# A change to a kernel

A Trainium2 kernel in raw Bass. Each change is traced through the code before it is run; then its result is given, and at the end why.

## The inputs

From the reference program:

~~~python
kernel_name = 'mk_flamingo_gated_d1_seqx_r2_4460f4'
~~~

The reference program's inputs, by name, type and shape:

~~~text
x: float32 [4, 1024, 512]
ctx_1024: float32 [4, 1024, 512]
g_xattn: float32 [1]
g_ffn: float32 [1]
L0_ffn_w_gate: float32 [1536, 512]
L0_ffn_w_up: float32 [1536, 512]
L0_ffn_w_down: float32 [512, 1536]
~~~

## The kernel

This version passes the check below.

~~~python
from contextlib import ExitStack
import concourse.bass as bass
import numpy as np
from concourse import mybir
ALU = mybir.AluOpType
ACT = mybir.ActivationFunctionType
AX = mybir.AxisListType
F32 = mybir.dt.float32
F32R = mybir.dt.float32r
F16 = mybir.dt.float16
I16 = mybir.dt.int16
U16 = mybir.dt.uint16
RMAX = bass.bass_isa.ReduceOp.max
B, T, H, NH, HD, I = 4, 1024, 512, 16, 32, 1536
N = B * T
NT = N // 128
OT = I // 128
CC = H // 128
NCH = N // 512
MAGIC = 12582912.0
QMAX = 32767.0
SCALE = float(np.float32(1.0) / np.sqrt(np.float32(HD)))
NQ = B * NH // 4
NHALF = 2 * NQ
LEAD = 3
class Program:
    def __init__(self, nc, ctx):
        self.nc, self.ctx = nc, ctx
        self.q = {e: [] for e in ("pe", "act", "dve", "pool", "sp")}
        self.sems, self.count = {}, {}
        self.seen = {e: {} for e in self.q}
    def sem(self, name):
        if name not in self.sems:
            self.sems[name] = self.ctx.enter_context(self.nc.semaphore(name))
            self.count[name] = 0
        return self.sems[name]
    def wait(self, eng, waits):
        for t in waits:
            if t is None:
                continue
            name, value = t
            if self.seen[eng].get(name, 0) >= value:
                continue
            self.seen[eng][name] = value
            s = self.sems[name]
            self.q[eng].append(lambda e, s=s, value=value: e.wait_ge(s, value))
    def op(self, eng, fn, waits, sig=True):
        self.wait(eng, waits)
        if not sig:
            self.q[eng].append(fn)
            return None
        name = "s_" + eng
        s = self.sem(name)
        self.count[name] += 1
        self.q[eng].append(lambda e: fn(e).then_inc(s, 1))
        return (name, self.count[name])
    def dma(self, key, out, in_, *waits, eng="sp"):
        self.wait(eng, waits)
        s = self.sem("d_" + key)
        self.count["d_" + key] += 16
        self.q[eng].append(lambda e: e.dma_start(out, in_).then_inc(s, 16))
        return ("d_" + key, self.count["d_" + key])
    def barrier(self):
        now = [(n, v) for n, v in self.count.items()]
        for e in self.q:
            self.wait(e, now)
    def mm(self, o, l, r, start, stop, *w, sig=False, skip=False):
        return self.op("pe", lambda e: e.matmul(o, l, r, start=start, stop=stop, skip_group_check=skip), w, sig)
    def tr(self, o, i, ident, *w, sig=False):
        return self.op("pe", lambda e: e.transpose(o, i, ident), w, sig)
    def act(self, o, i, f, *w, scale=1.0, bias=0.0):
        return self.op("act", lambda e: e.activation(o, i, f, bias=bias, scale=scale), w)
    def tt(self, eng, o, a, b, op, *w, sig=True):
        return self.op(eng, lambda e: e.tensor_tensor(o, a, b, op), w, sig)
    def ts(self, eng, o, a, s1, s2, op0, op1, *w, sig=True):
        if op1 is None:
            return self.op(eng, lambda e: e.tensor_scalar(o, a, s1, None, op0), w, sig)
        return self.op(eng, lambda e: e.tensor_scalar(o, a, s1, s2, op0, op1), w, sig)
    def stt(self, o, a, s, b, op0, op1, *w):
        return self.op("dve", lambda e: e.scalar_tensor_tensor(o, a, s, b, op0, op1), w)
    def maxabs(self, o, i, *w):
        return self.op("dve", lambda e: e.tensor_reduce(o, i, AX.X, ALU.max, apply_absolute_value=True), w)
    def rowmax(self, o, i, *w):
        return self.op("dve", lambda e: e.tensor_reduce(o, i, AX.X, ALU.max), w)
    def rowmin(self, o, i, *w):
        return self.op("dve", lambda e: e.tensor_reduce(o, i, AX.X, ALU.min), w)
    def product_max(self, o, a, b, acc, *w):
        return self.op("dve", lambda e: e.tensor_tensor_reduce(out=o, in0=a, in1=b, scale=1.0, scalar=0.0, op0=ALU.mult,
                                                               op1=ALU.max, accum_out=acc), w)
    def recip(self, o, i, *w):
        return self.op("dve", lambda e: e.reciprocal(o, i), w)
    def copy(self, eng, o, i, *w):
        return self.op(eng, lambda e: e.tensor_copy(o, i), w)
    def fill(self, eng, o, v, *w):
        return self.op(eng, lambda e: e.memset(o, v), w)
class Arena:
    def __init__(self, nc):
        self.nc, self.at, self.end = nc, (nc.sbuf_base + 63) // 64 * 64, nc.sbuf_usable_end // 64 * 64
    def __call__(self, name, shape, dt):
        size = int(np.prod(shape[1:])) * {F32: 4, F32R: 4, F16: 2, I16: 2, U16: 2}[dt]
        t = self.nc.alloc_sbuf_tensor_at(name, shape, dt, offset=self.at)
        self.at += (size + 63) // 64 * 64
        assert self.at <= self.end, (name, self.at, self.end)
        return t
def flamingo_block_kernel(nc, x, ctx_in, gx, gf, wg, wu, wd, cos_d, sin_d, id_d, bias_d, out):
    with ExitStack() as ctx:
        P = Program(nc, ctx)
        A = Arena(nc)
        build(nc, ctx, P, A, x, ctx_in, gx, gf, wg, wu, wd, cos_d, sin_d, id_d, bias_d, out)
        block = ctx.enter_context(nc.Block())
        @block.sync
        def _(e):
            for f in P.q["sp"]:
                f(e)
        @block.tensor
        def _(e):
            for f in P.q["pe"]:
                f(e)
        @block.vector
        def _(e):
            for f in P.q["dve"]:
                f(e)
        @block.scalar
        def _(e):
            for f in P.q["act"]:
                f(e)
        @block.gpsimd
        def _(e):
            for f in P.q["pool"]:
                f(e)
def build(nc, ctx, P, A, x, ctx_in, gx, gf, wg, wu, wd, cos_d, sin_d, id_d, bias_d, out):
    x2_d = nc.dram_tensor("x2_scratch", (N, H), F32).ap()
    gate_d = nc.dram_tensor("gate_scratch", (OT, 128, N), F32).ap()
    up_d = nc.dram_tensor("up_scratch", (OT, 128, N), F32).ap()
    wt_d = [[nc.dram_tensor(f"wt{m}{j}_scratch", (128, OT, H), F16).ap() for j in range(2)] for m in range(3)]
    xr = x.rearrange("b (i p) c -> b p i c", p=128)
    cr = ctx_in.rearrange("b (i p) c -> b p i c", p=128)
    x_rows = x.rearrange("b t c -> (b t) c")
    out_rows = out.rearrange("b t c -> (b t) c")
    x2r = x2_d.rearrange("(b i p) c -> b p i c", b=B, p=128)
    quad = [ctx.enter_context(nc.psum_tensor(f"quad{i}", [128, 1024], F32)) for i in range(4)]
    slotb = [quad[i // 2][:, 512 * (i % 2):512 * (i % 2) + 512] for i in range(4)]
    score = [quad[2][:, 0:512], quad[2][:, 512:1024]]
    num, den = quad[3][:, 0:512], quad[3][:, 512:1024]
    ident = A("ident", [128, 128], F32)
    gg = A("gg", [128, 2], F32)
    tg = A("tg", [128, 2], F32)
    half = A("half", [128, 8], F32)
    mv1 = A("mv1", [128, NT, 2], F32)
    mv2 = A("mv2", [128, NT, 2], F32)
    rs1 = A("rs1", [128, NT], F32)
    rs2 = A("rs2", [128, NT], F32)
    nwt = [A(f"nwt{i}", [128, 8], F32) for i in range(4)]
    ymax = A("ymax", [128, NT], F32)
    red = [A(f"red{i}", [128, 1], F32) for i in range(12)]
    qs = A("qs", [128, 24], F32)
    wmx = A("wmx", [128, 12], F32)
    mxt = A("mxt", [128, 48], F32)
    mxg = A("mxg", [128, 48], F32)
    start_of_phase = A.at
    t_id = P.dma("id", ident[:, :], id_d)
    P.dma("g", gg[:, 0:1], gx.rearrange("(a n) -> a n", a=1).to_broadcast([128, 1]))
    t_g = P.dma("g", gg[:, 1:2], gf.rearrange("(a n) -> a n", a=1).to_broadcast([128, 1]))
    t_tg = P.act(tg[:, :], gg[:, :], ACT.Tanh, t_g)
    t_half = P.fill("pool", half[:, :], -0.5)
    NXL, NWL, NWQ, NP = 4, 3, 2, 4
    cos = A("cos", [128, 8, HD], F32)
    sin = A("sin", [128, 8, HD], F32)
    biasr = A("biasr", [32, T], F32R)
    ones = A("ones", [128, HD], F32)
    xg = [A(f"xg{i}", [128, 8, 128], F32) for i in range(3)]
    cg = [A(f"cg{i}", [128, 8, 128], F32) for i in range(3)]
    xn = A("xn", [128, 8, 128], F32)
    t1 = [A(f"t1{i}", [128, 8, 128], F32) for i in range(2)]
    t2 = A("t2", [128, 8, 128], F32)
    hi = [A(f"hi{i}", [128, T], F32R) for i in range(2)]
    lo = [A(f"lo{i}", [128, T], F32R) for i in range(2)]
    QA = [A(f"QA{i}", [128, 2 * T], F32R) for i in range(4)]
    KA = [A(f"KA{i}", [128, 2 * T], F32R) for i in range(4)]
    Pb = [A(f"P{i}", [128, 4, 512], F32) for i in range(NP)]
    Ps = [A(f"Ps{i}", [128, 4, 512], F32) for i in range(2)]
    numT = A("numT", [128, 512], F32)
    denT = A("denT", [128, 512], F32)
    rdn = [A(f"rdn{i}", [128, 4, 4], F32) for i in range(2)]
    x2s = [A(f"x2s{i}", [128, 8, 128], F32) for i in range(2)]
    cm = [A(f"cm{i}", [128, 2, 16], F32) for i in range(2)]
    crow = [A(f"crow{i}", [16, 128], F32R) for i in range(2)]
    st1 = [A(f"st1{i}", [128, 6], F32) for i in range(2)]
    st2 = A("st2", [128, 8, 4, 6], F32)
    rmx = A("rmx", [128, 8, 4], F32)
    rmn = A("rmn", [128, 8, 4], F32)
    ya = [A(f"ya{i}", [128, 8], F32) for i in range(4)]
    wsc = A("wsc", [128, 12 * 16], F32)
    wrc = A("wrc", [128, 12 * 16], F32)
    x_and_w = A.at
    xl = [A(f"xl{i}", [128, H], F32) for i in range(NXL)]
    A.at = x_and_w
    wl = [A(f"wl{i}", [128, 512], F32) for i in range(NWL)]
    wq = [A(f"wq{i}", [128, 512], F32) for i in range(NWQ)]
    wh = [[A(f"wh{i}{j}", [128, 512], F16) for j in range(2)] for i in range(2)]
    end_of_attention = A.at
    P.dma("cs", cos[:, :, :], cos_d)
    t_cs = P.dma("cs", sin[:, :, :], sin_d)
    t_ones = P.fill("pool", ones[:, :], 1.0)
    slot_free = [None] * 4
    slot_at = [0]
    def slot():
        k = slot_at[0] % 4
        slot_at[0] += 1
        return k, slotb[k]
    rstd_done = [None]
    def rstd(mv, rs, a, last):
        s = slice(8 * a, 8 * a + 8)
        t = P.ts("dve", nwt[0][:, :], mv[:, s, 1], 1e-5, None, ALU.add, None, last, rstd_done[0])
        t0 = P.tt("pool", nwt[1][:, :], nwt[0][:, :], half[:, :], ALU.pow, t, t_half)
        t = P.tt("dve", nwt[2][:, :], nwt[1][:, :], nwt[1][:, :], ALU.mult, t0)
        t = P.tt("dve", nwt[3][:, :], nwt[2][:, :], nwt[0][:, :], ALU.mult, t)
        t = P.ts("dve", nwt[2][:, :], nwt[3][:, :], -0.5, 1.5, ALU.mult, ALU.add, t)
        t = P.tt("dve", rs[:, s], nwt[1][:, :], nwt[2][:, :], ALU.mult, t)
        rstd_done[0] = t
        return t
    xl_free = [None] * NXL
    st_free = [None, None]
    t_rs1 = [None] * B
    t_xl = {}
    def ln1_steps(first, last):
        a, z = 8 * first, 8 * last
        for n in range(a, z + 2):
            if n < z:
                k = n % NXL
                t_xl[n] = P.dma(f"xl{k}", xl[k][:, :], x_rows[128 * n:128 * n + 128, :], xl_free[k])
            if n >= a + 2:
                m = n - 2
                t = P.op("dve", lambda e, m=m: e.bn_stats(st1[m % 2][:, :], xl[m % NXL][:, :]), [t_xl[m], st_free[m % 2]])
                xl_free[m % NXL] = t
                st_free[m % 2] = P.op("dve", lambda e, m=m: e.bn_aggr(mv1[:, m, :], st1[m % 2][:, :]), [t])
                if m % 8 == 7:
                    t_rs1[m // 8] = rstd(mv1, rs1, m // 8, st_free[m % 2])
            yield
    wl_free = [None] * NWL
    wq_free = [None] * NWQ
    wh_free = [[None] * 2, [None] * 2]
    sc_free = [None]
    t_w = [[None] * 4 for _ in range(3)]
    n_w = [0]
    def w_tile(m, k):
        if m < 2:
            return (wg, wu)[m][128 * k:128 * k + 128, :]
        return wd[128 * (k // 3):128 * (k // 3) + 128, 512 * (k % 3):512 * (k % 3) + 512]
    def weight_steps(m):
        loaded, scaled = {}, {}
        def load(k):
            j = n_w[0] % NWL
            n_w[0] += 1
            loaded[k] = (j, P.dma(f"wl{j}", wl[j][:, :], w_tile(m, k), wl_free[j], eng="act"))
        def rounded(k):
            j, t = loaded[k]
            c = k % NWQ
            blk = wl[j][:, :].rearrange("p (b e) -> p b e", e=32)
            rb = wrc[:, 16 * k:16 * k + 16].unsqueeze(2).to_broadcast([128, 16, 32])
            sb = wsc[:, 16 * k:16 * k + 16].unsqueeze(2).to_broadcast([128, 16, 32])
            t = P.tt("dve", blk, blk, rb, ALU.mult, t, t_rc)
            t = P.ts("dve", wl[j][:, :], wl[j][:, :], MAGIC, MAGIC, ALU.add, ALU.subtract, t)
            t = P.tt("pool", wq[c][:, :].rearrange("p (b e) -> p b e", e=32), blk, sb, ALU.mult, t, t_sc, wq_free[c])
            wl_free[j] = t
            scaled[k] = t
            sc_free[0] = t
        def rest(n, h, s, ps, th):
            tl = P.tt("dve", wh[h][1][:, :], ps[:, 0:512], wh[h][0][:, :], ALU.subtract, th, wh_free[h][1])
            slot_free[s] = tl
            for i, tw in ((0, th), (1, tl)):
                if m < 2:
                    dst, src = wt_d[m][i][:, n, :], wh[h][i][:, :]
                else:
                    ct, pc = n // 3, n % 3
                    dst = wt_d[m][i][:, 4 * pc:4 * pc + 4, 128 * ct:128 * ct + 128]
                    src = wh[h][i][:, :].rearrange("p (a n) -> p a n", a=4)
                wh_free[h][i] = P.dma(f"wh{h}{i}", dst, src, tw)
            t_w[m] = wh_free[0] + wh_free[1]
        for k in range(14):
            if k < 12:
                load(k)
            if k >= 2:
                j, t = loaded[k - 2]
                t = P.maxabs(wsc[:, 16 * (k - 2):16 * (k - 2) + 16], wl[j][:, :].rearrange("p (b e) -> p b e", e=32), t, sc_free[0])
                wl_free[j] = t
            yield
        t = P.ts("dve", wsc[:, :], wsc[:, :], 1.0 / 7.0, 1e-12, ALU.mult, ALU.max, t)
        t_rc = P.recip(wrc[:, :], wsc[:, :], t, sc_free[0])
        t_mx = P.rowmax(wmx[:, 4 * m:4 * m + 1], wsc[:, :], t)
        yield
        t_mx = P.op("pool", lambda e: e.partition_all_reduce(wmx[:, 4 * m + 1:4 * m + 2], wmx[:, 4 * m:4 * m + 1], 128, RMAX), [t_mx])
        load(0)
        yield
        load(1)
        yield
        t = P.ts("dve", wmx[:, 4 * m + 2:4 * m + 3], wmx[:, 4 * m + 1:4 * m + 2], 1.0 / 256.0, None, ALU.mult, None, t_mx)
        t = P.recip(wmx[:, 4 * m + 3:4 * m + 4], wmx[:, 4 * m + 2:4 * m + 3], t)
        t_sc = P.ts("dve", wsc[:, :], wsc[:, :], wmx[:, 4 * m + 3:4 * m + 4], None, ALU.mult, None, t)
        for k in range(14):
            if k + 2 < 12:
                load(k + 2)
            late = []
            if k >= 2:
                n = k - 2
                c, h = n % NWQ, n % 2
                s, ps = slot()
                for a in range(4):
                    tp = P.tr(ps[:, 128 * a:128 * a + 128], wq[c][:, 128 * a:128 * a + 128], ident[:, :],
                              scaled[n], slot_free[s], t_id, sig=a == 3)
                wq_free[c] = tp
                th = P.act(wh[h][0][:, :], ps[:, 0:512], ACT.Copy, tp, wh_free[h][0])
                late.append(lambda: rest(n, h, s, ps, th))
            if k < 12:
                late.append(lambda: rounded(k))
            yield lambda: [f() for f in late]
    t_load = [None] * NQ
    xg_free = [None] * 3
    cg_free = [None] * 3
    t_rope = [[None, None] for _ in range(NQ)]
    xn_free = [None]
    t1_free = [None, None]
    t2_free = [None]
    hi_free = [None, None]
    def load_quad(p):
        b, g, k = p // 4, p % 4, p % 3
        c = slice(128 * g, 128 * g + 128)
        tb = P.dma(f"cg{k}", cg[k][:, :, :], cr[b, :, :, c], cg_free[k])
        ta = P.dma(f"xg{k}", xg[k][:, :, :], xr[b, :, :, c], xg_free[k])
        t_load[p] = (ta, tb)
    def normalize(p):
        b, k = p // 4, p % 3
        for i in range(8):
            n = 8 * b + i
            t = P.ts("dve", xn[:, i, :], xg[k][:, i, :], mv1[:, n, 0:1], rs1[:, n:n + 1], ALU.subtract, ALU.mult,
                     t_load[p][0], t_rs1[b], xn_free[0])
        return t
    def rope(p, w, ts_):
        src = cg[p % 3] if w else xn
        v = src[:, :, :].rearrange("p i (h d) -> p i h d", d=HD)
        o1 = t1[w][:, :, :].rearrange("p i (h d) -> p i h d", d=HD)
        o2 = t2[:, :, :].rearrange("p i (h d) -> p i h d", d=HD)
        cb = cos[:, :, :].unsqueeze(2).to_broadcast([128, 8, 4, HD])
        sb = sin[:, :, :].unsqueeze(2).to_broadcast([128, 8, 4, HD])
        ta = P.tt("pool", o1, v, cb, ALU.mult, ts_, t_cs, t1_free[w])
        yield
        P.tt("pool", o2[:, :, :, 0:16], v[:, :, :, 16:32], sb[:, :, :, 0:16], ALU.mult, t2_free[0])
        tb = P.tt("pool", o2[:, :, :, 16:32], v[:, :, :, 0:16], sb[:, :, :, 16:32], ALU.mult)
        yield
        t = P.tt("pool", t1[w][:, :, :], t1[w][:, :, :], t2[:, :, :], ALU.add, ta, tb)
        t2_free[0] = t
        if w == 0:
            xn_free[0] = tb
        t_rope[p][w] = t
        yield
    t_hl = [[None, None] for _ in range(NQ)]
    def transposed(p, w, half):
        s, ps = slot()
        for i in range(4):
            tp = P.tr(ps[:, 128 * i:128 * i + 128], t1[w][:, 4 * half + i, :], ident[:, :], t_rope[p][w], slot_free[s], t_id, sig=i == 3)
        if half:
            t1_free[w] = tp
        c = slice(512 * half, 512 * half + 512)
        th = P.act(hi[w][:, c], ps, ACT.Copy, tp, hi_free[w])
        def later():
            slot_free[s] = tl = P.tt("dve", lo[w][:, c], ps, hi[w][:, c], ALU.subtract, th, hi_free[w])
            t_hl[p][w] = (th, tl)
        return later
    buf_free = [None] * 4
    t_stack = [[None, None] for _ in range(NQ)]
    def stack(p):
        (qh, ql), (kh, kl) = t_hl[p]
        for j in range(2):
            k = 2 * (p % 2) + j
            h0 = 4 * (p % 4) + 2 * j
            for a in range(2):
                r = slice(32 * (2 * j + a), 32 * (2 * j + a) + 32)
                c = slice(a * T, a * T + T)
                for w, dst, rows in ((0, QA[k], ((hi, qh), (hi, qh), (lo, ql))), (1, KA[k], ((hi, kh), (lo, kl), (hi, kh)))):
                    for n, (src, ts_) in enumerate(rows):
                        P.dma(f"st{k}", dst[32 * n:32 * n + 32, c].bitcast(F32), src[w][r, :].bitcast(F32), ts_, buf_free[k])
            for i in range(2):
                t = P.dma(f"st{k}", KA[k][96 + i:97 + i, :].bitcast(F32).rearrange("a (h t) -> a h t", h=2),
                          biasr[16 * i + h0:16 * i + h0 + 2, :].bitcast(F32), t_bias, *t_aux[k])
            t_stack[p][j] = t
        for w in range(2):
            hi_free[w] = t_stack[p][1]
    cm_free = [None, None]
    crow_free = [None, None]
    t_max = [None] * NHALF
    t_c = [None] * NHALF
    def max_step(H, n):
        p, qc, c, h, qt = H // 2, H % 2, n % 2, n // 2 % 4, n // 8
        j, a = h // 2, h % 2
        k = 2 * (p % 2) + j
        q0 = a * T + 512 * qc + 128 * qt
        sl, ps = slot()
        tp = P.mm(ps, QA[k][0:98, q0:q0 + 128], KA[k][0:98, a * T + 512 * c:a * T + 512 * c + 512], True, True,
                  slot_free[sl], t_stack[p][j], *t_aux[k], sig=True)
        t = P.rowmax(cm[H % 2][:, c, 4 * h + qt:4 * h + qt + 1], ps, tp, cm_free[H % 2])
        slot_free[sl] = t
        if n == 31:
            t = P.tt("dve", cm[H % 2][:, 0, :], cm[H % 2][:, 0, :], cm[H % 2][:, 1, :], ALU.max, t)
        t_max[H] = t
    def row_of_maxima(H):
        p, qc, k = H // 2, H % 2, H % 2
        sl, ps = slot()
        tp = P.mm(ps[0:16, 0:128], cm[k][:, 0, :], ident[:, :], True, True, slot_free[sl], t_max[H], t_id, sig=True)
        cm_free[k] = tp
        t = P.act(crow[k][:, :], ps[0:16, 0:128], ACT.Copy, tp, crow_free[k], scale=-1.0)
        slot_free[sl] = t
        for j in range(2):
            u = 2 * (p % 2) + j
            for a in range(2):
                q0 = a * T + 512 * qc
                t_c[H] = P.dma(f"crow{k}", QA[u][98:99, q0:q0 + 512].bitcast(F32).rearrange("a (n q) -> a n q", q=128),
                               crow[k][8 * j + 4 * a:8 * j + 4 * a + 4, :].bitcast(F32), t, t_max[H])
        crow_free[k] = t_c[H]
    S_free = [None, None]
    P_free = [()] * NP
    n_step = [0]
    t_sum = {}
    Ps_free = [None, None]
    def scores(H, kt, h, pb):
        p, qc, j, a = H // 2, H % 2, h // 2, h % 2
        k = 2 * (p % 2) + j
        tp = P.mm(score[a], KA[k][0:99, a * T + 128 * kt:a * T + 128 * kt + 128],
                  QA[k][0:99, a * T + 512 * qc:a * T + 512 * qc + 512], True, True, S_free[a], t_c[H], sig=True)
        t = P.act(Pb[pb][:, h, :], score[a], ACT.Exp, tp, *P_free[pb], scale=SCALE)
        S_free[a] = t
        if qc == 1 and kt == 7:
            buf_free[k] = tp
        return t
    def pair_sum(H, n, b0, b1, t0, t1_):
        t_sum[(H, n)] = P.tt("pool", Ps[n % 2][:, :, :], Pb[b0][:, :, :], Pb[b1][:, :, :], ALU.add, t0, t1_, Ps_free[n % 2])
        for k in (b0, b1):
            P_free[k] = P_free[k] + (t_sum[(H, n)],)
    num_free, den_free, t_num = [None], [None], [None]
    numT_free, denT_free = [None], [None]
    t_numT, t_denT = {}, {}
    def pv_step(H, kt, pb, te):
        p, qc = H // 2, H % 2
        for h in range(4):
            tp = P.mm(num[32 * h:32 * h + 32, :], cg[p % 3][:, kt, 32 * h:32 * h + 32], Pb[pb][:, h, :], kt == 0, kt == 7,
                      num_free[0], te, t_load[p][1], sig=h == 3)
        P_free[pb] = P_free[pb] + (tp,)
        t_num[0] = tp
    def den_step(H, kt, pb, te):
        p, qc = H // 2, H % 2
        if kt % 2 == 1 and kt > 1:
            n = (kt - 3) // 2
            for h in range(4):
                td = P.mm(den[32 * h:32 * h + 32, :], ones[:, :], Ps[n % 2][:, h, :], n == 0, False,
                          den_free[0], t_sum[(H, n)], t_ones, sig=h == 3)
            Ps_free[n % 2] = td
        if kt >= 6:
            for h in range(4):
                tp = P.mm(den[32 * h:32 * h + 32, :], ones[:, :], Pb[pb][:, h, :], False, kt == 7, sig=h == 3)
            P_free[pb] = (tp,)
        if kt == 7:
            if qc == 1:
                cg_free[p % 3] = tp
            num_free[0] = t_numT[H] = P.act(numT[:, :], num, ACT.Copy, t_num[0], numT_free[0])
            den_free[0] = t_denT[H] = P.act(denT[:, :], den, ACT.Copy, tp, denT_free[0])
    x2s_free = [(), ()]
    rdn_free = [None, None]
    t_x2 = {}
    t_store = [None] * NQ
    t_rdn = [None, None]
    def post_den(H):
        qc = H % 2
        sl, ps = slot()
        for i in range(4):
            tp = P.tr(ps[:, 128 * i:128 * i + 128], denT[:, 128 * i:128 * i + 128], ident[:, :], slot_free[sl], t_denT[H], sig=i == 3)
        denT_free[0] = tp
        def later():
            d = ps.rearrange("p (i c) -> p i c", c=128)
            slot_free[sl] = t = P.recip(rdn[qc][:, :, :], d[:, :, 0::32], tp, rdn_free[qc])
            t_rdn[qc] = P.ts("dve", rdn[qc][:, :, :], rdn[qc][:, :, :], tg[:, 0:1], None, ALU.mult, None, t, t_tg)
        return later
    def post_num(H):
        p, qc = H // 2, H % 2
        b, g, k = p // 4, p % 4, p % 3
        y = x2s[p % 2][:, 4 * qc:4 * qc + 4, :]
        sl, ps = slot()
        for i in range(4):
            tp = P.tr(ps[:, 128 * i:128 * i + 128], numT[:, 128 * i:128 * i + 128], ident[:, :], slot_free[sl], t_numT[H], sig=i == 3)
        numT_free[0] = tp
        def later():
            v = ps.rearrange("p (i h d) -> p i h d", i=4, d=HD)
            t = P.tt("dve", y.rearrange("p i (h d) -> p i h d", d=HD), v,
                     rdn[qc][:, :, :].unsqueeze(3).to_broadcast([128, 4, 4, HD]), ALU.mult, tp, t_rdn[qc], *x2s_free[p % 2])
            slot_free[sl] = t
            rdn_free[qc] = t
            t_x2[H] = P.tt("pool", y, y, xg[k][:, 4 * qc:4 * qc + 4, :], ALU.add, t)
            if qc == 1:
                xg_free[k] = t_x2[H]
                t_store[p] = P.dma(f"x2s{p % 2}", x2r[b, :, :, 128 * g:128 * g + 128], x2s[p % 2][:, :, :], t_x2[H - 1], t_x2[H])
        return later
    st2_free = [None]
    t_st2 = [None]
    def post_stats(p, part):
        g, y = p % 4, x2s[p % 2]
        if part < 2:
            for i in range(4 * part, 4 * part + 4):
                t = P.op("dve", lambda e, i=i: e.bn_stats(st2[:, i, g, :], y[:, i, :]), [t_x2[2 * p], t_x2[2 * p + 1], st2_free[0]])
        elif part == 2:
            t = P.rowmax(rmx[:, :, g], y[:, :, :], t_x2[2 * p + 1], st2_free[0])
        else:
            t = P.rowmin(rmn[:, :, g], y[:, :, :], t_x2[2 * p + 1], st2_free[0])
            x2s_free[p % 2] = (t, t_store[p])
        t_st2[0] = t
    t_ym = [None]
    ya_free = [None]
    def ln2(b):
        s = slice(8 * b, 8 * b + 8)
        for i in range(8):
            t = P.op("dve", lambda e, i=i: e.bn_aggr(mv2[:, 8 * b + i, :], st2[:, i, :, :].rearrange("p g s -> p (g s)")), [t_st2[0]])
        ta = P.rowmax(ya[0][:, :], rmx[:, :, :], t_st2[0], ya_free[0])
        tb = P.rowmin(ya[1][:, :], rmn[:, :, :], t_st2[0])
        st2_free[0] = tb
        tr = rstd(mv2, rs2, b, t)
        t = P.tt("dve", ya[2][:, :], ya[0][:, :], mv2[:, s, 0], ALU.subtract, ta, t)
        t = P.tt("dve", ya[3][:, :], mv2[:, s, 0], ya[1][:, :], ALU.subtract, tb)
        t = P.tt("dve", ya[0][:, :], ya[2][:, :], ya[3][:, :], ALU.max, t)
        t = P.tt("dve", ymax[:, s], ya[0][:, :], rs2[:, s], ALU.mult, t, tr)
        ya_free[0] = t
        t_ym[0] = t
    def side():
        for i in range(NWL):
            wl_free[i] = xl_free[i]
        wq_free[0] = xl_free[NWL]
        for m in range(3):
            yield from weight_steps(m)
    def prepare(p):
        yield from rope(p, 1, t_load[p][1])
        yield from rope(p, 0, normalize(p))
    load_quad(0)
    for _ in rope(0, 1, t_load[0][1]):
        pass
    for _ in ln1_steps(0, 1):
        pass
    for _ in rope(0, 0, normalize(0)):
        pass
    load_quad(1)
    load_quad(2)
    t = P.dma("bias", Pb[NP - 1][0:32, 0:2, :].rearrange("p a n -> p (a n)"), bias_d)
    t_bias = P.copy("dve", biasr[:, :], Pb[NP - 1][0:32, 0:2, :].rearrange("p a n -> p (a n)"), t)
    P_free[NP - 1] = (t_bias,)
    t_aux = []
    for i in range(4):
        t_aux.append([P.fill("dve", QA[i][96:128, :].bitcast(F32), 1.0), P.fill("dve", KA[i][96:128, :].bitcast(F32), 1.0)])
    for i in range(4):
        transposed(0, 1 - i // 2, i % 2)()
    stack(0)
    for _ in prepare(1):
        pass
    jobs = [ln1_steps(1, B), side()]
    def side_step():
        while jobs:
            try:
                return next(jobs[0])
            except StopIteration:
                jobs.pop(0)
    def finish(f):
        if f is not None:
            f()
    prev = None
    pending = []
    for g in range(-8 - LEAD, 8 * NHALF + 10):
        hf, s = g // 8, g % 8
        m = g + 8 + LEAD
        p, qc = hf // 2, hf % 2
        inside = 0 <= hf < NHALF
        if hf >= 0 and qc == 0 and s == 4 and 3 <= p + 2 < NQ:
            load_quad(p + 2)
        if hf >= 0 and qc == 0 and s == 6 and p + 2 < NQ:
            while t_rs1[(p + 2) // 4] is None:
                finish(side_step())
            pending.append(prepare(p + 2))
        if pending and next(pending[0], True):
            pending.pop(0)
        if g == -5:
            for i in range(4):
                transposed(1, 1 - i // 2, i % 2)()
            stack(1)
        if hf >= 0 and qc == 0 and s == 0 and 0 < p < NQ - 1:
            stack(p + 1)
        hm, im = m // 8, m % 8
        maxima = 0 <= hm < NHALF
        if maxima:
            max_step(hm, 4 * im)
        if inside:
            pb = n_step[0] % NP
            n_step[0] += 1
            te = [scores(hf, s, 0, pb), scores(hf, s, 1, pb)]
        if maxima:
            max_step(hm, 4 * im + 1)
        if im == 1 and 1 <= hm <= NHALF:
            row_of_maxima(hm - 1)
        if prev is not None:
            pv_step(*prev)
        if maxima:
            max_step(hm, 4 * im + 2)
        if inside:
            te += [scores(hf, s, 2, pb), scores(hf, s, 3, pb)]
        later = None
        if hf >= 0 and qc == 1 and s >= 4 and p + 2 < NQ:
            later = transposed(p + 2, 1 - (s - 4) // 2, s % 2)
        elif s == 2 and 1 <= hf <= NHALF:
            later = post_den(hf - 1)
        elif s == 3 and 1 <= hf <= NHALF:
            later = post_num(hf - 1)
        elif hf >= 0:
            later = side_step()
        if maxima:
            max_step(hm, 4 * im + 3)
        finish(later)
        if prev is not None:
            den_step(*prev)
        if inside:
            P_free[pb] = ()
            if s in (1, 3, 5):
                pair_sum(hf, s // 2, prev[2], pb, prev[3], te[3])
            prev = (hf, s, pb, te[3])
        else:
            prev = None
        if qc == 0 and 1 <= p <= NQ and s in (4, 5, 6, 7):
            post_stats(p - 1, s - 4)
        if qc == 1 and s == 0 and 1 <= p <= NQ and p % 4 == 0:
            ln2(p // 4 - 1)
    while jobs:
        finish(side_step())
    gq_at = A.end - 2 * OT * N
    gq = nc.alloc_sbuf_tensor_at("gq", [128, OT, N], I16, offset=gq_at)
    Wg = [nc.alloc_sbuf_tensor_at(f"Wg{i}", [128, OT, H], F16, offset=A.end - (2 - i) * 2 * OT * H) for i in range(2)]
    A.at = start_of_phase
    x_hi = A("x_hi", [128, CC, N], F16)
    x_lo = A("x_lo", [128, CC, N], F16)
    NEV, GW = 3, 1024
    ev = [A(f"ev{i}", [128, GW], F32) for i in range(NEV)]
    after_x = A.at
    NXF = 4
    xf = [A(f"xf{i}", [128, H], F32) for i in range(NXF)]
    assert A.at <= gq_at
    n_red, n_qs = [0], [0]
    def scalar():
        k = n_qs[0]
        n_qs[0] += 1
        return qs[:, k:k + 1]
    def global_max(src, *w):
        a, b = red[2 * n_red[0]], red[2 * n_red[0] + 1]
        n_red[0] += 1
        t = P.rowmax(a[:, :], src, *w)
        t = P.op("pool", lambda e: e.partition_all_reduce(b[:, :], a[:, :], 128, RMAX), [t])
        return b, t
    def quant_scale(b, f, t, *w):
        s, r = scalar(), scalar()
        if f is None:
            t = P.ts("dve", s, b[:, :], 1.0 / QMAX, 1e-12, ALU.mult, ALU.max, t)
            t = P.recip(r, s, t)
            return s, r, t
        v, r0 = scalar(), scalar()
        t = P.ts("dve", v, b[:, :], f, 1.0 / QMAX, ALU.mult, ALU.mult, t, *w)
        t = P.ts("dve", s, v, 1e-12, None, ALU.max, None, t)
        t = P.recip(r0, s, t)
        t = P.tt("dve", r, r0, f, ALU.mult, t)
        return s, r, t
    end = [(n, v) for n, v in P.count.items()]
    for i in range(2):
        t_wg = P.dma("Wg", Wg[i][:, :, :], wt_d[0][i], *end)
    b0, t = global_max(ymax[:, :], t_ym[0])
    sx, rx, t_sx = quant_scale(b0, None, t)
    fg = scalar()
    fu = scalar()
    P.tt("dve", fg, sx, wmx[:, 2:3], ALU.mult, t_sx)
    t_f = P.tt("dve", fu, sx, wmx[:, 6:7], ALU.mult)
    xf_free = [None] * NXF
    t_xf = {}
    t_xt = {}
    t_x = [None] * NT
    xq_free = [None, None]
    def load_x(n):
        k = n % NXF
        t_xf[n] = P.dma(f"xf{k}", xf[k][:, :], x2_d[128 * n:128 * n + 128, :], xf_free[k], *end)
    def quant_x(n):
        k = n % NXF
        t = P.ts("dve", xf[k][:, :], xf[k][:, :], mv2[:, n, 0:1], rs2[:, n:n + 1], ALU.subtract, ALU.mult, t_xf[n])
        t_xt[n] = P.ts("dve", xf[k][:, :], xf[k][:, :], rx, MAGIC, ALU.mult, ALU.add, t, t_sx)
    def split_x(n):
        k = n % NXF
        z = n % 2
        ps = quad[3][:, 512 * z:512 * z + 512]
        for a in range(4):
            tp = P.tr(ps[:, 128 * a:128 * a + 128], xf[k][:, 128 * a:128 * a + 128], ident[:, :], t_xt[n], xq_free[z], *end, sig=a == 3)
        xf_free[k] = tp
        src = ps.rearrange("p (a n) -> p a n", a=4)
        c = slice(128 * n, 128 * n + 128)
        th = P.act(x_hi[:, :, c], src, ACT.Copy, tp, bias=-MAGIC)
        tl = P.stt(x_lo[:, :, c], src, MAGIC, x_hi[:, :, c], ALU.subtract, ALU.subtract, th)
        xq_free[z] = tl
        t_x[n] = tl
    q_free = [None] * 4
    ev_free = [()] * NEV
    n_ev = [0]
    def project(W, tw, wslot, ot, cp, dst_d, nq):
        z, e = n_ev[0] % nq, n_ev[0] % NEV
        n_ev[0] += 1
        for h in range(2):
            c0 = 1024 * cp + 512 * h
            mms = [(W[0], x_hi, c) for c in range(CC)] + [(W[0], x_lo, c) for c in range(CC)] + [(W[1], x_hi, c) for c in range(CC)]
            for n, (w_, x_, c) in enumerate(mms):
                tp = P.mm(quad[z][:, 512 * h:512 * h + 512], w_[:, wslot, 128 * c:128 * c + 128], x_[:, c, c0:c0 + 512],
                          n == 0, n == 11, q_free[z], tw, t_x[c0 // 128 + 3], sig=n == 11)
        t = P.act(ev[e][:, :], quad[z][:, :], ACT.Copy, tp, *ev_free[e])
        q_free[z] = t
        m = P.maxabs(mxt[:, 4 * ot + cp:4 * ot + cp + 1], ev[e][:, :], t)
        d = P.dma(f"ev{e}", dst_d[ot, :, 1024 * cp:1024 * cp + 1024], ev[e][:, :], t)
        ev_free[e] = (m, d)
        return tp, m, d
    for n in range(10):
        if n < 8:
            load_x(n)
        if 1 <= n < 9:
            quant_x(n - 1)
        if n >= 2:
            split_x(n - 2)
    t_gd, t_ud = {}, {}
    for cp in range(4):
        for ot in range(OT):
            _, m, t_gd[(ot, cp)] = project(Wg, t_wg, ot, ot, cp, gate_d, 3)
            if cp < 3:
                n = 8 * cp + 8 + ot
                if ot < 8:
                    load_x(n)
                if 1 <= ot < 9:
                    quant_x(n - 1)
                if 2 <= ot < 10:
                    split_x(n - 2)
    q_free[3] = xq_free[1]
    gate_done = m
    bg, t = global_max(mxt[:, :], m)
    sg, rg, t_sg = quant_scale(bg, fg, t, t_f)
    A.at = after_x
    NGT, NSG = 3, 2
    Wu = [[A(f"Wu{i}{j}", [128, 1, H], F16) for j in range(2)] for i in range(2)]
    gt = [A(f"gt{i}", [128, GW], F32) for i in range(NGT)]
    sgm = [A(f"sgm{i}", [128, GW], F32) for i in range(NSG)]
    sgq = [A(f"sgq{i}", [128, GW], U16) for i in range(NSG)]
    gab = A("gab", [128, GW], I16)
    assert A.at <= gq_at, (A.at, gq_at)
    gt_free = [None] * NGT
    sgm_free = [None] * NSG
    sgq_free = [None] * NSG
    gab_free = [None]
    t_gt, t_gq = {}, {}
    f2 = scalar()
    t_f2 = P.ts("dve", f2, sg, 1.0 / 65536.0, None, ALU.mult, None, t_sg)
    def view(n):
        return gq[:, n // 4, GW * (n % 4):GW * (n % 4) + GW]
    def load_gate(n):
        k = n % NGT
        t_gt[n] = P.dma(f"gt{k}", gt[k][:, :], gate_d[n // 4, :, GW * (n % 4):GW * (n % 4) + GW],
                        gt_free[k], t_gd[(n // 4, n % 4)], gate_done)
    def sigmoid(n, *w):
        k = n % NSG
        t = P.act(sgm[k][:, :], view(n), ACT.Sigmoid, t_gq[n], sgm_free[k], t_sg, scale=sg)
        t = P.ts("dve", sgq[k][:, :], sgm[k][:, :], 65536.0, 65535.0, ALU.mult, ALU.min, t, sgq_free[k])
        sgm_free[k] = t
        return t
    def gate_a(n):
        k = n % NSG
        t_gq[n] = P.act(view(n), gt[n % NGT][:, :], ACT.Copy, t_gt[n], t_sg, scale=rg)
        gt_free[n % NGT] = t_gq[n]
        ts_ = sigmoid(n)
        t = P.stt(gab[:, :], view(n), -1.0, view(n), ALU.mult, ALU.max, t_gq[n], gab_free[0])
        t = P.product_max(sgm[k][:, :], gab[:, :], sgq[k][:, :], mxg[:, n:n + 1], t, ts_)
        gab_free[0] = t
        sgm_free[k] = t
        sgq_free[k] = t
        return t
    def gate_b(n, r2, t_r2):
        k = n % NSG
        t = sigmoid(n)
        t = P.stt(view(n), sgq[k][:, :], r2, view(n), ALU.mult, ALU.mult, t, t_r2)
        sgq_free[k] = t
        t_gq[n] = t
    Wu_free = [gate_done, gate_done]
    t_wu = [None, None]
    def load_wu(ot):
        k = ot % 2
        for i in range(2):
            t_wu[k] = P.dma(f"Wu{k}", Wu[k][i][:, 0, :], wt_d[1][i][:, ot, :], Wu_free[k], xf_free[0], xf_free[1], xf_free[2], xf_free[3])
    load_wu(0)
    load_gate(0)
    load_gate(1)
    step = 0
    for ot in range(OT):
        if ot + 1 < OT:
            load_wu(ot + 1)
        for cp in range(4):
            tp, m, t_ud[(ot, cp)] = project(Wu[ot % 2], t_wu[ot % 2], 0, ot, cp, up_d, 4)
            for n in (2 * step, 2 * step + 1):
                if n < 48:
                    if n + 2 < 48:
                        load_gate(n + 2)
                    ta = gate_a(n)
                else:
                    if n == 48:
                        b2, t = global_max(mxg[:, :], ta)
                        s2, r2, t_r2 = quant_scale(b2, f2, t, t_f2)
                    gate_b(n - 48, r2, t_r2)
            step += 1
        Wu_free[ot % 2] = tp
    up_mm = tp
    bu, t = global_max(mxt[:, :], m)
    su, ru, t_su = quant_scale(bu, fu, t, t_f)
    end = [(n, v) for n, v in P.count.items()]
    A.at = start_of_phase
    NUF, NUQ = 4, 2
    Wd = [A(f"Wd{i}", [128, OT, H], F16) for i in range(2)]
    uf = [A(f"uf{i}", [128, GW], F32) for i in range(NUF)]
    uq = [A(f"uq{i}", [128, GW], I16) for i in range(NUQ)]
    pab = [A(f"pab{i}", [128, GW], I16) for i in range(2)]
    pr = A("pr", [128, GW], F32)
    oh = [A(f"oh{i}", [128, OT, 512], F16) for i in range(2)]
    ol_ = [A(f"ol{i}", [128, OT, 512], F16) for i in range(2)]
    oq = [A(f"oq{i}", [128, 512], I16) for i in range(2)]
    NXR = 3
    xr2 = [A(f"xr2{i}", [128, H], F32) for i in range(NXR)]
    assert A.at <= gq_at, (A.at, gq_at)
    uf_free = [None] * NUF
    uq_free = [None] * NUQ
    pab_free = [None] * 2
    t_uf = {}
    n_uf = [0]
    def load_up(key, ot, sl, w):
        k = n_uf[0] % NUF
        n_uf[0] += 1
        t_uf[key] = (k, P.dma(f"uf{k}", uf[k][:, 0:w], up_d[ot, :, sl], uf_free[k], *end))
    def load_product(n):
        load_up(n, n // 4, slice(GW * (n % 4), GW * (n % 4) + GW), GW)
    for n in range(NUF - 1):
        load_product(n)
    for i in range(2):
        t_wd = P.dma("Wd", Wd[i][:, :, :], wt_d[2][i], *end)
    pr_free = None
    for n in range(48):
        if n + NUF - 1 < 48:
            load_product(n + NUF - 1)
        k, t = t_uf[n]
        t = P.act(uq[n % NUQ][:, :], uf[k][:, :], ACT.Abs, t, t_su, uq_free[n % NUQ], *end, scale=ru)
        uf_free[k] = t
        tg_ = P.stt(pab[n % 2][:, :], view(n), -1.0, view(n), ALU.mult, ALU.max, pab_free[n % 2], *end)
        t = P.product_max(pr[:, :], uq[n % NUQ][:, :], pab[n % 2][:, :], mxt[:, n:n + 1], t, tg_)
        uq_free[n % NUQ] = t
        pab_free[n % 2] = t
    o_free = [None] * 2
    oq_free = [None] * 2
    xr_free = [None] * NXR
    t_o, t_xr = {}, {}
    def load_o(ch, ot):
        load_up((ch, ot), ot, slice(512 * ch, 512 * ch + 512), 512)
    todo = [(ch, ot) for ch in range(NCH) for ot in range(OT)]
    for n in range(NUF - 1):
        load_o(*todo[n])
    bo, t = global_max(mxt[:, :], t)
    fo = scalar()
    t_fo = P.tt("dve", fo, s2, su, ALU.mult)
    so, ro, t_so = quant_scale(bo, fo, t, t_fo)
    fin = scalar()
    t_fin = P.ts("dve", fin, so, wmx[:, 10:11], tg[:, 1:2], ALU.mult, ALU.mult, t_so)
    def make_o(n):
        ch, ot = todo[n]
        if n + NUF - 1 < len(todo):
            load_o(*todo[n + NUF - 1])
        k, t = t_uf[(ch, ot)]
        c = ch % 2
        t = P.act(uq[n % NUQ][:, 0:512], uf[k][:, 0:512], ACT.Copy, t, uq_free[n % NUQ], scale=ru)
        uf_free[k] = t
        t = P.stt(oq[n % 2][:, :], uq[n % NUQ][:, 0:512], ro, gq[:, ot, 512 * ch:512 * ch + 512], ALU.mult, ALU.mult, t, t_so, oq_free[n % 2])
        uq_free[n % NUQ] = t
        t = P.act(oh[c][:, ot, :], oq[n % 2][:, :], ACT.Copy, t, o_free[c])
        t = P.tt("dve", ol_[c][:, ot, :], oq[n % 2][:, :], oh[c][:, ot, :], ALU.subtract, t, o_free[c])
        oq_free[n % 2] = t
        t_o[(ch, ot)] = t
    def load_xr(n):
        k = n % NXR
        t_xr[n] = P.dma(f"xr2{k}", xr2[k][:, :], x2_d[128 * n:128 * n + 128, :], xr_free[k], *end)
    d_free = [None] * 8
    def down(ch, i):
        n = 4 * ch + i
        k, z, xb = ch % 2, n % 8, n % NXR
        ps = quad[z // 2][:, 512 * (z % 2):512 * (z % 2) + 512]
        sl = slice(128 * i, 128 * i + 128)
        m = 0
        for ot in range(OT):
            for l, r in ((oh, 0), (ol_, 0), (oh, 1)):
                tp = P.mm(ps, l[k][:, ot, sl], Wd[r][:, ot, :], m == 0, m == 3 * OT - 1,
                          d_free[z], t_wd, t_o[(ch, ot)], sig=m == 3 * OT - 1)
                m += 1
        t = P.stt(xr2[xb][:, :], ps, fin, xr2[xb][:, :], ALU.mult, ALU.add, tp, t_xr[n], t_fin)
        d_free[z] = t
        xr_free[xb] = P.dma(f"out{xb}", out_rows[128 * n:128 * n + 128, :], xr2[xb][:, :], t)
        if i == 3:
            o_free[k] = tp
    load_xr(0)
    for n in range(OT):
        make_o(n)
    for ch in range(NCH):
        for i in range(4):
            if 4 * ch + i + 1 < NT:
                load_xr(4 * ch + i + 1)
            if ch + 1 < NCH:
                for n in range(OT * (ch + 1) + 3 * i, OT * (ch + 1) + 3 * i + 3):
                    make_o(n)
            down(ch, i)
    P.wait("sp", [(n, v) for n, v in P.count.items() if n.startswith("d_")])
_INS = ['x', 'ctx_1024', 'g_xattn', 'g_ffn', 'L0_ffn_w_gate', 'L0_ffn_w_up', 'L0_ffn_w_down']
def constants():
    inv = (1.0 / np.float32(10000.0) ** (np.arange(0, HD, 2, dtype=np.float32) / np.float32(HD))).astype(np.float32)
    ang = np.outer(np.arange(T, dtype=np.float32), inv).astype(np.float32)
    ang = np.concatenate([ang, ang], axis=-1).astype(np.float64)
    cos, sin = np.cos(ang).astype(np.float32), np.sin(ang).astype(np.float32)
    sin[:, :HD // 2] *= -1
    tab = lambda a: np.ascontiguousarray(a.reshape(8, 128, HD).transpose(1, 0, 2))
    slope = 2.0 ** (-8.0 * np.arange(1, NH + 1) / NH)
    row = slope.astype(np.float32).astype(np.float64)[:, None] * (np.arange(T) - (T - 1))[None, :] / SCALE
    part = lambda a: (a.astype(np.float32).view(np.uint32) & np.uint32(0xFFFFF000)).view(np.float32)
    top = part(row)
    rest = part(row - top)
    return {"cos": tab(cos), "sin": tab(sin), "ident": np.eye(128, dtype=np.float32),
            "alibi": np.concatenate([top, rest], axis=0)}
def kernel(**inputs):
    import numpy as _np
    import concourse.bacc as _bacc
    from concourse import mybir as _mybir
    from concourse.bass_utils import run_bass_kernel_spmd as _run
    nc = _bacc.Bacc("TRN2", target_bir_lowering=False, num_devices=1)
    arrays, args = {}, []
    given = {n: _np.ascontiguousarray(inputs[n]) for n in _INS}
    for name, a in {**given, **constants()}.items():
        arrays[f"in_{name}_dram"] = a
        args.append(nc.dram_tensor(f"in_{name}_dram", a.shape, _mybir.dt.from_np(a.dtype), kind="ExternalInput").ap())
    args.append(nc.dram_tensor("out_0_dram", (B, T, H), _mybir.dt.float32, kind="ExternalOutput").ap())
    flamingo_block_kernel(nc, *args)
    r = _run(nc, [arrays], core_ids=[0])
    return r.results[0]["out_0_dram"]
~~~

## The check

Each version is built for the chip and then run in the instruction-level simulator with its race detector on. The run must end, and the outputs must be finite and agree with the reference within bounds. A version can fail by a data race, a semaphore race, a deadlock, NaN or inf, wrong values, a read of memory that it has not written, or a refusal by the build. The simulator fills memory that was never written with NaN and refuses most reads of bytes that still belong to an earlier tile. The race detector takes semaphore waits and drains, with what follows from them, as order. Queue order serves between TensorE's matmuls and transposes, except in the row-tile case below; on another engine it does not order a compute instruction's write after an earlier compute instruction's read, whatever the distance. It also counts as data races, when nothing orders them, two engines on one PSUM bank and 32-partition quadrant, reads included; two matmuls from different row tiles of one tiling mode into one bank and quadrant; and two Pool instructions in which different Q7 cores both read or both write the same 16 partitions, the cores being counted from each operand's start partition. A wait on an engine's compute instruction covers its earlier compute instructions. Most reads of SBUF or PSUM bytes last written under another tensor's name are refused, padding included.

## Change 1, to the kernel above

~~~diff
--- before.py
+++ after.py
@@ -213,12 +213,14 @@
         s = slice(8 * a, 8 * a + 8)
         t = P.ts("dve", nwt[0][:, :], mv[:, s, 1], 1e-5, None, ALU.add, None, last, rstd_done[0])
         t0 = P.tt("pool", nwt[1][:, :], nwt[0][:, :], half[:, :], ALU.pow, t, t_half)
+        yield
+        yield
         t = P.tt("dve", nwt[2][:, :], nwt[1][:, :], nwt[1][:, :], ALU.mult, t0)
         t = P.tt("dve", nwt[3][:, :], nwt[2][:, :], nwt[0][:, :], ALU.mult, t)
+        yield
         t = P.ts("dve", nwt[2][:, :], nwt[3][:, :], -0.5, 1.5, ALU.mult, ALU.add, t)
-        t = P.tt("dve", rs[:, s], nwt[1][:, :], nwt[2][:, :], ALU.mult, t)
-        rstd_done[0] = t
-        return t
+        rstd_done[0] = P.tt("dve", rs[:, s], nwt[1][:, :], nwt[2][:, :], ALU.mult, t)
+        return rstd_done[0]
     xl_free = [None] * NXL
     st_free = [None, None]
     t_rs1 = [None] * B
@@ -235,7 +237,7 @@
                 xl_free[m % NXL] = t
                 st_free[m % 2] = P.op("dve", lambda e, m=m: e.bn_aggr(mv1[:, m, :], st1[m % 2][:, :]), [t])
                 if m % 8 == 7:
-                    t_rs1[m // 8] = rstd(mv1, rs1, m // 8, st_free[m % 2])
+                    t_rs1[m // 8] = yield from rstd(mv1, rs1, m // 8, st_free[m % 2])
             yield
     wl_free = [None] * NWL
     wq_free = [None] * NWQ
@@ -321,16 +323,16 @@
     xn_free = [None]
     t1_free = [None, None]
     t2_free = [None]
-    hi_free = [None, None]
+    hi_free = [(), ()]
     def load_quad(p):
         b, g, k = p // 4, p % 4, p % 3
         c = slice(128 * g, 128 * g + 128)
         tb = P.dma(f"cg{k}", cg[k][:, :, :], cr[b, :, :, c], cg_free[k])
         ta = P.dma(f"xg{k}", xg[k][:, :, :], xr[b, :, :, c], xg_free[k])
         t_load[p] = (ta, tb)
-    def normalize(p):
+    def normalize(p, first, last):
         b, k = p // 4, p % 3
-        for i in range(8):
+        for i in range(first, last):
             n = 8 * b + i
             t = P.ts("dve", xn[:, i, :], xg[k][:, i, :], mv1[:, n, 0:1], rs1[:, n:n + 1], ALU.subtract, ALU.mult,
                      t_load[p][0], t_rs1[b], xn_free[0])
@@ -361,9 +363,9 @@
         if half:
             t1_free[w] = tp
         c = slice(512 * half, 512 * half + 512)
-        th = P.act(hi[w][:, c], ps, ACT.Copy, tp, hi_free[w])
+        th = P.act(hi[w][:, c], ps, ACT.Copy, tp, *hi_free[w])
         def later():
-            slot_free[s] = tl = P.tt("dve", lo[w][:, c], ps, hi[w][:, c], ALU.subtract, th, hi_free[w])
+            slot_free[s] = tl = P.tt("dve", lo[w][:, c], ps, hi[w][:, c], ALU.subtract, th, *hi_free[w])
             t_hl[p][w] = (th, tl)
         return later
     buf_free = [None] * 4
@@ -384,7 +386,7 @@
                           biasr[16 * i + h0:16 * i + h0 + 2, :].bitcast(F32), t_bias, *t_aux[k])
             t_stack[p][j] = t
         for w in range(2):
-            hi_free[w] = t_stack[p][1]
+            hi_free[w] = t_stack[p]
     cm_free = [None, None]
     crow_free = [None, None]
     t_max = [None] * NHALF
@@ -514,18 +516,20 @@
     ya_free = [None]
     def ln2(b):
         s = slice(8 * b, 8 * b + 8)
+        ta = P.rowmax(ya[0][:, :], rmx[:, :, :], t_st2[0], ya_free[0])
+        tb = P.rowmin(ya[1][:, :], rmn[:, :, :], t_st2[0])
         for i in range(8):
             t = P.op("dve", lambda e, i=i: e.bn_aggr(mv2[:, 8 * b + i, :], st2[:, i, :, :].rearrange("p g s -> p (g s)")), [t_st2[0]])
-        ta = P.rowmax(ya[0][:, :], rmx[:, :, :], t_st2[0], ya_free[0])
-        tb = P.rowmin(ya[1][:, :], rmn[:, :, :], t_st2[0])
-        st2_free[0] = tb
-        tr = rstd(mv2, rs2, b, t)
+        st2_free[0] = t
+        yield
+        tr = yield from rstd(mv2, rs2, b, t)
         t = P.tt("dve", ya[2][:, :], ya[0][:, :], mv2[:, s, 0], ALU.subtract, ta, t)
         t = P.tt("dve", ya[3][:, :], mv2[:, s, 0], ya[1][:, :], ALU.subtract, tb)
         t = P.tt("dve", ya[0][:, :], ya[2][:, :], ya[3][:, :], ALU.max, t)
         t = P.tt("dve", ymax[:, s], ya[0][:, :], rs2[:, s], ALU.mult, t, tr)
         ya_free[0] = t
         t_ym[0] = t
+        yield
     def side():
         for i in range(NWL):
             wl_free[i] = xl_free[i]
@@ -533,14 +537,16 @@
         for m in range(3):
             yield from weight_steps(m)
     def prepare(p):
-        yield from rope(p, 1, t_load[p][1])
-        yield from rope(p, 0, normalize(p))
+        for i, _ in enumerate(rope(p, 1, t_load[p][1])):
+            t = normalize(p, 3 * i, min(3 * i + 3, 8))
+            yield
+        yield from rope(p, 0, t)
     load_quad(0)
     for _ in rope(0, 1, t_load[0][1]):
         pass
     for _ in ln1_steps(0, 1):
         pass
-    for _ in rope(0, 0, normalize(0)):
+    for _ in rope(0, 0, normalize(0, 0, 8)):
         pass
     load_quad(1)
     load_quad(2)
@@ -565,7 +571,7 @@
     def finish(f):
         if f is not None:
             f()
-    prev = None
+    prev, later = None, None
     pending = []
     for g in range(-8 - LEAD, 8 * NHALF + 10):
         hf, s = g // 8, g % 8
@@ -578,14 +584,13 @@
             while t_rs1[(p + 2) // 4] is None:
                 finish(side_step())
             pending.append(prepare(p + 2))
-        if pending and next(pending[0], True):
-            pending.pop(0)
+        for task in list(pending):
+            if next(task, task) is task:
+                pending.remove(task)
         if g == -5:
             for i in range(4):
                 transposed(1, 1 - i // 2, i % 2)()
             stack(1)
-        if hf >= 0 and qc == 0 and s == 0 and 0 < p < NQ - 1:
-            stack(p + 1)
         hm, im = m // 8, m % 8
         maxima = 0 <= hm < NHALF
         if maxima:
@@ -596,6 +601,9 @@
             te = [scores(hf, s, 0, pb), scores(hf, s, 1, pb)]
         if maxima:
             max_step(hm, 4 * im + 1)
+        finish(later)
+        if hf >= 0 and qc == 0 and s == 0 and 0 < p < NQ - 1:
+            stack(p + 1)
         if im == 1 and 1 <= hm <= NHALF:
             row_of_maxima(hm - 1)
         if prev is not None:
@@ -615,7 +623,6 @@
             later = side_step()
         if maxima:
             max_step(hm, 4 * im + 3)
-        finish(later)
         if prev is not None:
             den_step(*prev)
         if inside:
@@ -628,9 +635,13 @@
         if qc == 0 and 1 <= p <= NQ and s in (4, 5, 6, 7):
             post_stats(p - 1, s - 4)
         if qc == 1 and s == 0 and 1 <= p <= NQ and p % 4 == 0:
-            ln2(p // 4 - 1)
+            pending.append(ln2(p // 4 - 1))
+    finish(later)
     while jobs:
         finish(side_step())
+    for task in pending:
+        for _ in task:
+            pass
     gq_at = A.end - 2 * OT * N
     gq = nc.alloc_sbuf_tensor_at("gq", [128, OT, N], I16, offset=gq_at)
     Wg = [nc.alloc_sbuf_tensor_at(f"Wg{i}", [128, OT, H], F16, offset=A.end - (2 - i) * 2 * OT * H) for i in range(2)]
~~~

### Trace

1. The diff in order.
 - `rstd` becomes a generator with three yields; it touches `nwt`, `rs1`/`rs2` and `rstd_done`.
 - `ln1_steps` takes its result with `yield from`.
 - `hi_free` becomes a tuple or list of two tokens.
 - `normalize` takes a range of i over `xn`.
 - `transposed` splats `hi_free`; `stack` stores `t_stack[p]`.
 - `ln2` becomes a generator, with the `ya` reductions moved first and `st2_free` set to the last `bn_aggr`.
 - `prepare` interleaves `normalize` with `rope(p, 1)`.
 - `later` survives into the next iteration: `finish(later)` moves from the end of an iteration to after `max_step(hm, 4 * im + 1)` of the next one. `stack(p + 1)` moves behind it.
 - `pending` tasks all advance once per iteration; leftovers are drained after the loop.

2. `rstd` interleaving: can two generators share `nwt` at once? `ln1_steps(1, 4)` has 26 loop yields (n = 8..33) plus 3 for each of 3 batches, so 35. Side steps in the loop: hf 0 gives 8, then odd halves give 2 and even halves 6, so 34 by the end of hf 7. The 35th is at hf 8, s 0 and the generator ends at s 1. `ln2(0)` is appended at hf 9, s 0 and starts an iteration later. Different `ln2` tasks are 64 iterations apart. Each `nwt[0]` write also takes `rstd_done[0]`. No overlap.

3. Is `t_rs1` ready when `normalize` needs it? Batch 1 is first needed at hf 4, s 6. Its tile 15 is handled at the 10th step and `rstd` ends three steps later; 22 steps have been taken by then. The `while t_rs1[...] is None` loop therefore stays idle, and it cannot advance a weight generator over an unfinished lambda.

4. `prepare(p + 2)` starts at s 6. Calls to `next` fall at s 6, 7, 0, 1, 2, 3: three for w = 1 with i = 0..2, 3..5, 6..7, then three for w = 0. `t_rope[p][0]` is set in the sixth, at s 3. `transposed` begins at s 4 of the odd half. The pool multiply of `rope(p, 0, t)` waits for the last normalize token, which covers the earlier DVE ones. This closes.

5. `hi_free`: both `d_st` tokens are now waited for, where one was before. `wait` accepts `*hi_free[w]`, an empty tuple included. More order, not less.

6. PSUM slots under the deferred `later`: suppose `transposed` takes slot k. Then `max_step(.., 4*im+3)` takes k+1, and the next iteration's two `max_step` calls take k+2 and k+3. `finish(later)` then sets `slot_free[k]`, before `row_of_maxima` or `max_step(.., 4*im+2)` can take k. The fit is exact over four slots, so the bank reuse is ordered.

7. Weight lambdas close over the generator's k, n, s, ps, th. The next `side_step` comes after `finish(later)` in the following iteration, and the post-loop `finish(later)` precedes the drain. `scaled[k]` and `wl_free` are set before the generator resumes. Closed.

8. `stack(p + 1)` at s 0 needs `t_hl` of the last `transposed`, made at s 7. `finish(later)` is immediately ahead of it. The maxima for half 2(p+1) begin at g = 16p + 5, after the stack. Closed.

9. `post_den` is created at s 2 and finished at s 3 before `post_num` is called, so `t_rdn[qc]` is set. `post_num(hf - 1)` is created at s 3 and now finished in the middle of s 4. `post_stats(p - 1, 0)` is at the end of s 4, so `t_x2` exists. What else reads state set by this deferred closure? It sets `slot_free[sl]`, `rdn_free[qc]`, `t_x2[H]`, `xg_free[k]` and `t_store[p]`.

10. `xg_free` is read in `load_quad`: `ta = P.dma(f"xg{k}", xg[k][:, :, :], xr[...], xg_free[k])`. The caller, at the top of the iteration, is `if hf >= 0 and qc == 0 and s == 4 and 3 <= p + 2 < NQ: load_quad(p + 2)`. That is before `finish(later)` of the same iteration. First trip: hf 2, p = 1, s 4 calls `load_quad(3)`, with k = 3 % 3 = 0. The pending closure is `post_num(1)`: H = 1, p = 0, k = 0, qc = 1. Its `t_x2[H] = P.tt("pool", y, y, xg[k][:, 4 * qc:4 * qc + 4, :], ALU.add, t)` reads `xg[0][:, 4:8, :]` and has not been recorded. `xg_free[0]` is still `None`, so the DMA that rewrites all of `xg0` waits for nothing belonging to that read.

11. Does another wait order them? The same call's `cg` DMA makes SP wait for `cg_free[0]`, the last denominator matmul of half 1, issued at hf 2, s 0. That comes before the numerator transposes at s 3, the DVE multiply and the pool add. No earlier SP wait can carry the pool count of an add that is not yet recorded. In the other direction, the add waits for the DVE token `t`, which rests on the `numT` transposes and `t_rdn`; none depends on the `d_xg0` increment of quad 3. SP and Pool are separate engines, ordered only by semaphores, as the Trainium skill's architecture page states for all engines. The write and the read are unordered.

12. A middle trip: hf 10, p = 5, `load_quad(7)`, k = 1. The pending `post_num(9)` reads `xg[4 % 3]` = `xg[1]`. `xg_free[1]` holds only the token of quad 1. The fault recurs. The last load, p + 2 = 15 at p = 13, k = 0, meets `post_num(25)` for quad 12, k = 0, in the same way. If the DMA lands first, the residual adds the wrong x tile, which would also give finite wrong values.

13. Remaining: `ln2` reads `rmx`, `rmn` and `st2` with `t_st2[0]` at its first segment. Its final DVE token for `bn_aggr` covers the earlier reductions. `ymax` is drained before `global_max` uses `t_ym[0]`. No fault there.

14. Weighing: the missing wait of step 10 exists in every load from quad 3 to quad 15. It is a DMA write against a pool read of the same `xg` bytes with no semaphore path either way. Wrong values may follow from the same cause, but the race detector should report the unordered pair first. The forecast is a data race on `xg0` at `load_quad(3)`.

Verdict before the run: it fails with a data race (chance of passing: 3 in 100).

### Result

The version failed with a data race.

~~~text
RaceCondition: Single-core race (core 0)
READ(xg0_82) without proper synchronization with prior op WRITE(xg0_82) that updates d_xg0 to 32, but this READ only waited on d_xg0 >= 16. The prior op is SDMA packets on HWDGE queue of SP (qSPDynamicHW) engines 0,1,2,3,4,5,6,7,8,9,10,11,12,13,14,15 (#127 on engine 0).
Prior Instruction I-342 :  SP DMACopy out=[dt.float32@xg0_82_set:[[1024, 128], [128, 8], [1, 128]]] in=[dt.float32@in_x_dram_set+384:[[512, 128], [65536, 8], [1, 128]]] queue=qSPDynamicHW mode=Copy oob_is_err=True cce_op=AluOpType.bypass single_packet=False ant_dge_precooked=True  update:S[d_xg0]+=16
Current Instruction I-21562 :  PL TensorTensor wait:S[s_dve]>=220 out=[dt.float32@x2s0_114_set+512:[[1024, 128], [1, 512]]] in=[dt.float32@x2s0_114_set+512:[[1024, 128], [1, 512]], dt.float32@xg0_82_set+512:[[1024, 128], [1, 512]]] op=AluOpType.add  update:S[s_pool]++1
~~~

## Trying a fix

Step 10 found it. I-342 is the `xg` DMA of `load_quad(3)`, raising `d_xg0` to 32. I-21562 is the pool add of `post_num(1)`, which reads `xg0` from offset 512 and belongs to count 16. `xg_free[0]` was still `None`.

~~~diff
--- before.py
+++ after.py
@@ -579,6 +579,4 @@
         p, qc = hf // 2, hf % 2
         inside = 0 <= hf < NHALF
-        if hf >= 0 and qc == 0 and s == 4 and 3 <= p + 2 < NQ:
-            load_quad(p + 2)
         if hf >= 0 and qc == 0 and s == 6 and p + 2 < NQ:
             while t_rs1[(p + 2) // 4] is None:
@@ -603,4 +601,6 @@
             max_step(hm, 4 * im + 1)
         finish(later)
+        if hf >= 0 and qc == 0 and s == 4 and 3 <= p + 2 < NQ:
+            load_quad(p + 2)
         if hf >= 0 and qc == 0 and s == 0 and 0 < p < NQ - 1:
             stack(p + 1)
~~~

At s 4 `finish(later)` now records the pool add in `xg_free[k]` before `load_quad(p + 2)` reads it, for quads 3 to 15. `t_load` is still set two iterations before `prepare`. Every wait names an already recorded token, so the moved SP entries close no cycle, and no count or space changes. What remains is a second race that the first report hid; the slots, `hi_free`, `xn_free` and `nwt` recount clean. Chance of passing: 91 in 100.

The patched version passed the check.

The pass confirms that moving both lines of `load_quad` behind `finish(later)` orders the reported pair; the second race that the try names as remaining did not appear. It was not run on a chip. This cures the fault and keeps every line of change 1. Given up is only the earlier place of the refill: its DMAs now enter the SP queue behind the `x2s` store that `post_num` records. By the code, the top of s 5 would also do, since `prepare` starts at s 6.

## Why change 1 failed

The deciding rule is one of recording order. `load_quad` takes the value that `xg_free[k]` holds at the call, so a token stored later adds no wait to a DMA already recorded. This comes from the kernel's `dma` and `wait`; the Trainium skill's architecture page adds that engines synchronise only through semaphores.

Before the change, `finish(later)` ran at the end of s 3, so `xg_free[k]` held the add's Pool token when s 4 called `load_quad`.

On a chip. The DMA could overwrite quad 0's x before the residual add reads it.

The trace in hindsight. Step 10 decided it, by asking who reads `xg_free` before the deferred closure writes it. Step 11 ruled out a path through `cg_free[0]`. The recounts of steps 2 and 3 hold: 35 yields, 34 side steps by the end of hf 7, and 22 steps before hf 4, s 6. By the code the token is stale for all 13 loads from quad 3 to quad 15. The first run settles only the reported pair on `xg0`; the recurrences of step 12 and wrong values in the output were not shown by a run. The pass of the patched version agrees with steps 2 to 9 and 13, which found nothing in the other moved parts.

To carry over. When a closure that records a "free" token is deferred to the next loop iteration, list each token it sets and check that no reader of that token is called between the old place and the new one, above all a DMA that refills the buffer.
